# A change to a kernel

A Trainium2 kernel in raw Bass. Each change is traced through the code before it is run; then its result is given, and at the end why.

## The inputs

From the reference program:

~~~python
kernel_name = 'mk_cond_seq_d4_seqx_r8_f50ac7'
~~~

The reference program's inputs, by name, type and shape:

~~~text
x: float32 [2, 512, 128]
cond_1024: float32 [2, 128]
fside_BxSx3_0: float32 [2, 512, 3]
L0_cond_norm1_w: float32 [128]
L0_cond_qkv_w: float32 [384, 128]
L0_cond_q_norm_w: float32 [8]
L0_cond_k_norm_w: float32 [8]
L0_cond_proj_w: float32 [128, 128]
L0_cond_proj_b: float32 [128]
L0_cond_norm2_w: float32 [128]
L0_cond_w1: float32 [341, 128]
L0_cond_w3: float32 [341, 128]
L0_cond_w2: float32 [128, 341]
L0_cond_ada_w: float32 [768, 128]
L0_cond_ada_b: float32 [768]
L1_cond_Wqkv: float32 [128, 384]
L1_cond_Wproj: float32 [128, 128]
L1_cond_bproj: float32 [128]
L1_cond_W1: float32 [128, 512]
L1_cond_b1: float32 [512]
L1_cond_W2: float32 [512, 128]
L1_cond_b2: float32 [128]
L1_cond_g1: float32 [128]
L1_cond_be1: float32 [128]
L1_cond_g2: float32 [128]
L1_cond_be2: float32 [128]
L1_cond_Wada: float32 [128, 768]
L1_cond_bada: float32 [768]
L2_cond_wq: float32 [128, 128]
L2_cond_wk: float32 [32, 128]
L2_cond_wv: float32 [32, 128]
L2_cond_wo: float32 [128, 128]
L2_cond_w1: float32 [512, 128]
L2_cond_b1: float32 [512]
L2_cond_w2: float32 [128, 512]
L2_cond_b2: float32 [128]
L2_cond_wc: float32 [768, 128]
L2_cond_bc: float32 [768]
L3_cond_ada_w: float32 [128, 768]
L3_cond_ada_b: float32 [768]
L3_cond_ssm_w1: float32 [128, 128]
L3_cond_ssm_b1: float32 [128]
L3_cond_ssm_w2: float32 [128, 128]
L3_cond_ssm_b2: float32 [128]
L3_cond_ff_w1: float32 [128, 256]
L3_cond_ff_b1: float32 [256]
L3_cond_ff_w2: float32 [256, 128]
L3_cond_ff_b2: float32 [128]
~~~

## The kernel

This version passes the check below. Parts that the changes do not touch are left out, as marked.

~~~python
from contextlib import ExitStack
import concourse.bass as bass
from concourse import mybir
B, N, D = 2, 512, 128
LAYERS = 4
ATT_LAYERS = 3
H, HD = 16, 8
R = 4
# ... lines 9 to 14 stand in the diff
VW = 32
SCALE = float(HD) ** -0.5
NEG = -1e30
HID0 = 341
HID_TILES = [3, 4, 4, 2]
EPS = [1e-6, 1e-5, 1e-5, 1e-6]
# ... lines 21 to 25 left out
MODB0, NW0, NB0, HB0 = 0, 16, 24, 32
# ... lines 27 to 34 stand in the diff
Q = 4
def make_plan():
    plan = {}
    def put(point, *stage):
        plan.setdefault(point, []).append(stage)
        if stage[0] == "norm" and (stage[1], stage[3]) in BIAS_ROWS:
# ... lines 41 to 63 stand in the diff
            for i in range(HID_TILES[0]):
                p = put(p + 3, "swiglu", l, b, i)
# ... lines 66 to 70 left out
    def last_block(p, b):
# ... lines 72 to 74 left out
        p = put(p + 2, "ssm_out", 3, b)
        p = put(p + 2, "norm", 3, b, 1)
# ... lines 77 to 89 stand in the diff
    for l in range(1, LAYERS):
        put(base + 14 + 14 * l, "modcol", l)
        put(base + 16 + 14 * l, "gate", l)
    for a in range(N_ATT):
        l, b = divmod(a, B)
        for g in range(GROUPS):
            G = a * GROUPS + g
            put(base + Q * (4 * G + 4) + 2, "max_rows", G)
# ... lines 98 to 109 stand in the diff
PLAN = make_plan()
LAST_POINT = max(max(PLAN), Q * (LEAD + TICKS + LAG + 1)) + 1
def stages(name=None):
    out = [s for p in sorted(PLAN) for s in PLAN[p]]
    return [s[1:] for s in out if s[0] == name] if name else out
def spare_uses():
    out = []
    for s in stages():
        if s[0] in ("modcol", "gate", "fold", "max_rows", "hT", "oT", "out", "v", "q", "k", "ssm", "ssm_out"):
            out.append(s)
        elif s[0] == "qk_rows":
            out += [("q_rows", *s[1:]), ("k_rows", *s[1:])]
        elif s[0] == "swiglu":
            out += [("gate_half", *s[1:]), ("up_half", *s[1:])]
        elif s[0] == "up":
            out += [("up", *s[1:], i) for i in range(HID_TILES[s[1]])]
        elif s[0] == "down" and s[3] == 0:
            out.append(("down", *s[1:3]))
    return out
SPARE = {s: n for n, s in enumerate(spare_uses())}
assert len(SPARE) == len(spare_uses())
def order(name):
# ... lines 132 to 137 stand in the diff
    return min(128, HID0 - 128 * i) if l == 0 else 128
def program(nc, t_in, out):
    f32, bf16, i32 = mybir.dt.float32, mybir.dt.bfloat16, mybir.dt.int32
    ALU, ACT, AX = mybir.AluOpType, mybir.ActivationFunctionType, mybir.AxisListType
    ctx = ExitStack()
    with ctx:
        def sb(name, shape, dt=f32):
            return ctx.enter_context(nc.sbuf_tensor(name, shape, dt))
        def sem(name):
            return ctx.enter_context(nc.semaphore(name))
# ... lines 148 to 154 left out
        wout_g = [[sb(f"wout_g{l}", [128, D]), wout[l]] for l in range(LAYERS)]
# ... lines 156 to 159 left out
        cond = sb("cond", [128, B])
        cond_t = sb("cond_t", [128, B])
        cond_silu = sb("cond_silu", [128, B])
        cond_wide = sb("cond_wide", [128, 2, B, 128])
# ... lines 164 to 167 left out
        pos = sb("pos", [128, B * TT * 3])
        turns = sb("turns", [128, B * TT * 3])
        angle = sb("angle", [128, B * TT * 3])
        angle_c = sb("angle_c", [128, B * TT * 3])
        sin3 = sb("sin3", [128, B, TT, 3])
        cos3 = sb("cos3", [128, B, TT, 3])
        sin_w = sb("sin_w", [128, B, 2 * TT, 3 * H])
        cos_w = sb("cos_w", [128, B, 2 * TT, 3 * H])
        ident = sb("ident", [128, 128])
# ... lines 177 to 183 stand in the diff
        msq = sb("msq", [128, TT])
        ve = sb("ve", [128, TT])
        rstd = sb("rstd", [128, TT])
        xn = sb("xn", [128, TT, D])
        hT = sb("hT", [128, N])
        hidden = sb("hidden", [128, 4, N])
        tanh_a = sb("tanh_a", [128, N])
# ... lines 191 to 196 stand in the diff
        kx = [sb(f"kx{b}", [128, H, N], bf16) for b in range(B)]
        vx = [sb(f"vx{b}", [128, TT * H, VW]) for b in range(B)]
# ... lines 199 to 201 left out
        max_rows = sb("max_rows", [3 * R, 2, N], bf16)
        probs = sb("probs", [128, 8, N])
        o_sb = sb("o_sb", [128, 2, N])
# ... lines 205 to 215 stand in the diff
        ld_qkv = [sem(f"ld_qkv{l}") for l in range(ATT_LAYERS)]
        ld_w = [sem(f"ld_w{l}") for l in range(LAYERS)]
# ... lines 218 to 223 stand in the diff
        cond_tanh = sem("cond_tanh")
        cond_ready = sem("cond_ready")
        mod_ready = sem("mod_ready")
        gated_ready = sem("gated_ready")
        angles_ready = sem("angles_ready")
        sines_ready = sem("sines_ready")
        spare_full = [sem(f"spare_full{i}") for i in range(2)]
        spare_free = [sem(f"spare_free{i}") for i in range(2)]
        xb_ready = sem("xb_ready")
        var_ready = sem("var_ready")
        rstd_ready = sem("rstd_ready")
# ... lines 235 to 242 stand in the diff
        lo_ready = sem("lo_ready")
        sp_terms = [sem(f"sp_terms{b}") for b in range(B)]
        pool_terms = [sem(f"pool_terms{b}") for b in range(B)]
        smax_full = sem("smax_full")
        smax_free = sem("smax_free")
# ... lines 248 to 250 left out
        exp_done = sem("exp_done")
# ... lines 252 to 257 stand in the diff
        def wait_full(eng, *use):
            n = SPARE[use]
            eng.wait_ge(spare_full[n % 2], n // 2 + 1)
        def full(*use):
            return spare_full[SPARE[use] % 2]
        def free(*use):
            return spare_free[SPARE[use] % 2]
        def wait_taken(eng, *use):
            n = SPARE[use]
            eng.wait_ge(spare_free[n % 2], n // 2 + 1)
        def wait_free(pe, *use):
            n = SPARE[use]
            if n >= 2:
                pe.wait_ge(spare_free[n % 2], n // 2)
        def att(a):
            l, b = divmod(a, B)
            return l, b
        def max_keys(l, qt):
            return 128 * (qt + 1) if CAUSAL[l] else N
# ... lines 277 to 284 left out
            return max_tick(tick - LAG - 1, None)
# ... lines 286 to 300 stand in the diff
                    sp.dma_start(wqkv[l][:, :, :], t_in[f"wqkv{l}"].rearrange("p (c f) -> p c f", f=D)).then_inc(ld_qkv[l], 16)
                else:
                    sp.dma_start(wssm[:, :], t_in["wssm"]).then_inc(ld_w[l], 16)
                sp.dma_start(wout[l][:, :], t_in[f"wout{l}"]).then_inc(ld_w[l], 16)
                sp.dma_start(wup[l][:, :], t_in[f"wup{l}"]).then_inc(ld_w[l], 16)
                sp.dma_start(wdown[l][:, :, :], t_in[f"wdown{l}"].rearrange("(t p) f -> p t f", p=128)).then_inc(ld_w[l], 16)
            def max_rows_out(G):
                a, g = divmod(G, GROUPS)
# ... lines 309 to 335 stand in the diff
                        sp.dma_start(out[b].rearrange("(t p) f -> p t f", p=128), x[b][:, :, :]).then_inc(stored, 16)
# ... lines 337 to 348 stand in the diff
                               base=0, pattern=[[-1, 128]], channel_multiplier=1)
            pool.affine_select(out=mask_s[:, :], in_=mask_s[:, :], compare_op=ALU.is_ge, fill=NEG,
# ... lines 351 to 360 stand in the diff
                if l == 0:
                    pool.wait_ge(ld_small, 16 * 4)
# ... lines 363 to 374 left out
                last.then_inc(gated_ready, 1)
# ... lines 376 to 400 stand in the diff
                        i = int(s[0] == "k_mid")
                        n = 2 * (s[1] * B + s[2]) + i
# ... lines 403 to 410 stand in the diff
        def _(act):
            act.dma_start(cond[:, :], t_in["cond"]).then_inc(ld_cond, 16)
            act.dma_start(pos[:, :].rearrange("p (b t c) -> p b t c", b=B, c=3)[:, 0],
                          t_in["pos"][0].rearrange("(t p) c -> p t c", p=128)).then_inc(ld_small, 16)
            act.dma_start(pos[:, :].rearrange("p (b t c) -> p b t c", b=B, c=3)[:, 1],
# ... lines 416 to 427 stand in the diff
                    return
                a, g, kt, v = it
                l, b = att(a)
                j = R * v + r
                n = N - first_query(l, kt)
# ... lines 433 to 439 stand in the diff
                    return
# ... lines 441 to 445 left out
            def stage(s):
                if s[0] == "max_rows":
                    G = s[1]
                    wait_full(act, *s)
                    if G >= 2:
# ... lines 451 to 456 stand in the diff
                    act.wait_ge(mod_ready, MODS[(l,)] + 1)
                    nc.scalar.activation(hT[:, :], bank(*s)[:, :], ACT.Identity, bias=mod_shift[:, l, w, b:b + 1],
                                         scale=mod_scale[:, l, w, b:b + 1]).then_inc(free(*s), 1)
                elif s[0] == "oT":
# ... lines 461 to 471 stand in the diff
                    wait_taken(act, "k" if i else "q", s[1], s[2])
                    nc.scalar.activation(parts[i][:, 1, :], rest[i], ACT.Copy).then_inc(mid_ready, 1)
                elif s[0] == "v":
                    wait_full(act, *s)
                    act.wait_ge(consts_ready, 1 + B)
                    nc.scalar.activation(vx[s[2]][:, :, 0:HD], bank(*s)[:, :].rearrange("p (c d) -> p c d", d=HD),
                                         ACT.Copy).then_inc(free(*s), 1)
                elif s[0] == "swiglu":
                    k = hid_rows(0, s[3])
                    wait_full(act, "gate_half", *s[1:])
                    nc.scalar.activation(tanh_a[0:k, :], bank("gate_half", *s[1:])[0:k, :], ACT.Tanh,
                                         scale=0.5).then_inc(tanh_ready, 1)
                elif s[0] == "up":
# ... lines 485 to 503 left out
        def _(dve):
            steps = [0]
            def link(ins):
# ... lines 507 to 536 stand in the diff
                for wide, three in ((sin_w, sin3), (cos_w, cos3)):
# ... lines 538 to 544 left out
            def maxima(tick, r):
# ... lines 546 to 550 left out
                i = R * t + r
# ... lines 552 to 558 stand in the diff
                    if G >= 2:
                        wait_full(dve, "max_rows", G - 2)
# ... lines 561 to 565 left out
                    link(nc.vector.tensor_copy(part[0], m3))
# ... lines 567 to 586 stand in the diff
                if l == 0:
                    link(nc.vector.tensor_tensor(msq[:, :], mv[:, :, 0], mv[:, :, 0], ALU.mult))
                    nc.vector.scalar_tensor_tensor(ve[:, :], msq[:, :], EPS[l], mv[:, :, 1], ALU.add,
                                                   ALU.add).then_inc(var_ready, 1)
                else:
                    nc.vector.tensor_scalar(ve[:, :], mv[:, :, 1], EPS[l], None, ALU.add).then_inc(var_ready, 1)
            def stage(s):
# ... lines 594 to 599 stand in the diff
                        col[:, MODB0 + 4 * l:MODB0 + 4 * l + 4].rearrange("p (c a) -> p c a", a=1).to_broadcast([128, 4, B]),
                        ALU.add).then_inc(free(*s), 1)
# ... lines 602 to 608 left out
                elif s[0] == "gate":
# ... lines 610 to 614 left out
                    for b in range(B):
                        last = nc.vector.tensor_tensor(
# ... lines 617 to 630 stand in the diff
                        prev = [h for h, k in HTS.items() if k == n - 1][0]
                        wait_full(dve, "hT", *prev)
                    for t in range(TT):
                        if l == 0:
                            last = nc.vector.tensor_scalar(xn[:, t, :], x[b][:, t, :], rstd[:, t:t + 1], None, ALU.mult)
# ... lines 636 to 650 stand in the diff
                            qk[:, i, :].rearrange("p (t d h) -> p t d h", d=HD, h=H),
                            bank(name, *s[1:])[:, :].rearrange("p (t d h) -> p t d h", d=HD, h=H),
                            rs.to_broadcast([128, TT, HD, H]), ALU.mult)
                        last.then_inc(free(name, *s[1:]), 1)
# ... lines 655 to 681 left out
                elif s[0] == "fold":
# ... lines 683 to 691 left out
                    nc.vector.tensor_tensor(
# ... lines 693 to 704 stand in the diff
                    nc.vector.scalar_tensor_tensor(tanh_a[0:k, :], tanh_a[0:k, :], 1.0, bank("gate_half", *s[1:])[0:k, :],
                                                   ALU.add, ALU.mult).then_inc(free("gate_half", *s[1:]), 1)
                    wait_taken(dve, "gate_half", *s[1:])
                    wait_full(dve, "up_half", *s[1:])
                    nc.vector.scalar_tensor_tensor(hidden[0:k, s[3], :], tanh_a[0:k, :], 0.5, bank("up_half", *s[1:])[0:k, :],
                                                   ALU.mult, ALU.mult).then_inc(free("up_half", *s[1:]), 1)
# ... lines 711 to 716 left out
        def _(pe):
            mm = nc.tensor.matmul
            def scores_for_max(tick, r):
# ... lines 720 to 727 left out
                if t % ATT_TICKS == 0 and r == 0:
                    pe.wait_ge(sp_terms[b], 16 * 12 * (l + 1))
# ... lines 730 to 741 stand in the diff
                if it is None:
# ... lines 743 to 745 left out
                j = R * v + r
# ... lines 747 to 760 stand in the diff
# ... lines 761 to 771 left out
                for r in range(R):
                    last = mm(o_acc[VW * r:VW * r + VW, q0:N], vx[b][:, H * kt + R * g + r, :],
                              probs[:, (R * v + r) % 8, 0:N - q0], start=kt == 0, stop=kt == TT - 1)
                last.then_inc(pv_done, 1)
            def stage(s):
                if s[0] == "modcol":
                    l = s[1]
                    c = cond if l == 0 else cond_silu
# ... lines 780 to 814 left out
                elif s[0] == "oT":
                    for g in range(GROUPS):
                        wait_taken(pe, "fold", GROUPS * (s[1] * B + s[2]) + g)
                    wait_free(pe, *s)
                    for t in range(TT):
# ... lines 820 to 830 stand in the diff
                    l, b = s[1:]
                    wait_taken(pe, "oT", *s[1:])
# ... lines 833 to 841 stand in the diff
# ... lines 842 to 889 left out
                elif s[0] == "ssm":
# ... lines 891 to 893 left out
                    mm(bank(*s)[:, :], wssm[:, :], hT[:, :], start=True, stop=True).then_inc(full(*s), 1)
                elif s[0] == "ssm_out":
                    wait_taken(pe, "ssm", 3, s[2])
# ... lines 897 to 905 stand in the diff
                    if t == 0:
                        for i in range(HID_TILES[l]):
                            wait_taken(pe, "up_half" if l == 0 else "up", l, b, i)
                        pe.wait_ge(gated_ready, l + 1)
                        wait_free(pe, *use)
                    for i in range(HID_TILES[l]):
# ... lines 912 to 919 stand in the diff
# ... lines 920 to 930 left out
    turned = np.arange(D).reshape(H, HD).T.reshape(D)
# ... lines 932 to 941 left out
    rows = [v["L0_cond_proj_b"], v["L1_cond_bproj"], v["L1_cond_b2"], v["L2_cond_b2"], v["L3_cond_ssm_b2"],
            v["L3_cond_ff_b2"]]
# ... lines 944 to 961 left out
    t_in = {k: nc.dram_tensor(f"in_{k}", a.shape, mybir.dt.float32, kind="ExternalInput").ap() for k, a in arrays.items()}
# ... lines 963 to 966 left out
~~~

## The check

Each version is built for the chip and then run in the instruction-level simulator with its race detector on. The run must end, and the outputs must be finite and agree with the reference within bounds. A version can fail by a data race, a semaphore race, a deadlock, NaN or inf, wrong values, a read of memory that it has not written, or a refusal by the build. The simulator fills memory that was never written with NaN and refuses most reads of bytes that still belong to an earlier tile.

## Change 1, to the kernel above

~~~diff
--- before.py
+++ after.py
@@ -9,6 +9,7 @@
 GROUPS = H // R
 TT = N // 128
 TERMS = 9
+NEWTON_STEPS = 3
 TERM_ROWS = TERMS * HD
 MAX_ROWS = 3
 ROWS = TERM_ROWS + MAX_ROWS
@@ -27,8 +28,13 @@
 HID_BIAS = {1: HB0, 2: HB0 + 4, 3: HB0 + 9}
 SSM_BIAS = HB0 + 8
 COL_VECS = HB0 + 11
+MAX_BANKS = 3
+ST_BANKS = 2
+NORM_GAP = 2
+HT_GAP = 2
+PARTS_GAP = 3
 LAG = 6
-LEAD = 6
+LEAD = 5
 ATT_TICKS = GROUPS * TT
 N_ATT = ATT_LAYERS * B
 TICKS = N_ATT * ATT_TICKS
@@ -41,23 +47,24 @@
             if stage[1]:
                 put(point, "bias", *stage[1:])
         return point
-    def pre(p, l, b, gap):
-        p = put(p + gap, "hT", l, b, 0)
-        if l == 0:
-            p = put(p + gap, "qk_rows", l, b)
-            p = put(p + 2 * gap, "qk_scale", l, b)
-            put(p + 2, "v", l, b)
-            p = put(p + 2 * gap, "rope", l, b)
-            p = put(p + 2 * gap, "q", l, b)
-            p = put(p, "k", l, b)
-        else:
-            p = put(p + gap, "q", l, b)
-            p = put(p, "k", l, b)
+    def rows(p, b):
+        put(p, "norm", 0, b, 0)
+        put(p + 1, "hT", 0, b, 0)
+        put(p + 2, "qk_rows", 0, b)
+        put(p + 3, "qk_scale", 0, b)
+        put(p + 4, "v", 0, b)
+        return put(p + 5, "rope", 0, b)
+    def parts(p, l, b):
+        put(p, "q", l, b)
+        put(p, "k", l, b)
+        put(p, "q_terms", l, b, 0)
         p = put(p + 1, "q_mid", l, b)
         p = put(p, "k_mid", l, b)
+        for i in range(1, 3):
+            put(p + 3 * i - 1, "q_terms", l, b, i)
+        put(p + 8, "k_low_terms", l, b)
         if l:
             p = put(p + 2, "v", l, b)
-        p = put(p, "terms", l, b)
         return p
     def mlp(p, l, b, gap):
         if l == 0:
@@ -77,13 +84,16 @@
         p = put(p + 2, "hT", 3, b, 1)
         p = mlp(p, 3, b, 2)
         put(p, "store", b)
-    put(0, "modcol", 0)
-    put(1, "norm", 0, 0, 0)
-    put(4, "spread")
-    pre(2, 0, 0, 2)
+    put(0, "stats", 0)
+    put(1, "modcol", 0)
+    put(2, "angles")
+    put(2, "spread")
+    parts(rows(0, 0) + 1, 0, 0)
     base = Q * LEAD
-    put(base, "norm", 0, 1, 0)
-    pre(base, 0, 1, 3)
+    put(8, "stats", 1)
+    rows(8, 1)
+    parts(base + PARTS_GAP, 0, 1)
+    put(base + 3, "condition")
     put(base + 22, "gate", 0)
     for b in range(B):
         put(base + 23, "bias", 0, b, 0)
@@ -98,12 +108,13 @@
             p = put(base + Q * (4 * G + LAG + 5), "fold", G)
         p = put(p + 1, "oT", l, b)
         p = put(p + 2, "out", l, b)
-        p = put(p + 1, "norm", l, b, 1)
-        p = put(p + 2, "hT", l, b, 1)
+        p = put(p + NORM_GAP, "norm", l, b, 1)
+        p = put(p + HT_GAP, "hT", l, b, 1)
         p = mlp(p, l, b, 1)
         if l + 1 < ATT_LAYERS:
-            p = put(p + 1, "norm", l + 1, b, 0)
-            pre(p, l + 1, b, 1)
+            p = put(p + NORM_GAP, "norm", l + 1, b, 0)
+            p = put(p + HT_GAP, "hT", l + 1, b, 0)
+            parts(p + 1, l + 1, b)
         else:
             last_block(p, b)
     return plan
@@ -132,6 +143,10 @@
     return {s: n for n, s in enumerate(stages(name))}
 NORMS = order("norm")
 HTS = order("hT")
+OUTPUTS = {}
+for _s in stages():
+    if _s[0] in ("out", "ssm_out") or (_s[0] == "down" and _s[3] == 0):
+        OUTPUTS[_s[:3]] = len(OUTPUTS)
 MODS = order("modcol")
 BIASED = stages("bias")
 def hid_rows(l, i):
@@ -177,7 +192,8 @@
         ident16 = sb("ident16", [128, 128], bf16)
         mask_s = sb("mask_s", [128, 128], bf16)
         mask_t = sb("mask_t", [128, 128], bf16)
-        minus_half = sb("minus_half", [128, 2 * TT * H])
+        ones3 = sb("ones3", [MAX_ROWS, N], bf16)
+        minus_half = sb("minus_half", [128, TT])
         x = [sb(f"x{b}", [128, TT, D]) for b in range(B)]
         bn = sb("bn", [128, TT, 6])
         mv = sb("mv", [128, TT, 2])
@@ -191,6 +207,7 @@
         qk = sb("qk", [128, 2, N])
         ss = sb("ss", [128, 2 * TT * H])
         qk_rs = sb("qk_rs", [128, 2 * TT * H])
+        newton = sb("newton", [128, 2 * TT * H])
         parts = [sb(f"{n}_parts", [128, 3, N], bf16) for n in "qk"]
         rest = [qk[:, 0, :], qk[:, 1, :]]
         qx = [sb(f"qx{b}", [128, H, N], bf16) for b in range(B)]
@@ -205,11 +222,11 @@
         rden = sb("rden", [128, TT, R])
         o_rows = sb("o_rows", [128, TT, D])
         oT = sb("oT", [128, N])
-        smax = [ctx.enter_context(nc.psum_tensor(f"smax{i}", [128, N], f32)) for i in range(2)]
-        st = [ctx.enter_context(nc.psum_tensor(f"st{i}", [128, N], f32)) for i in range(3)]
+        smax = [ctx.enter_context(nc.psum_tensor(f"smax{i}", [128, N], f32)) for i in range(MAX_BANKS)]
+        st = [ctx.enter_context(nc.psum_tensor(f"st{i}", [128, N], f32)) for i in range(ST_BANKS)]
         o_acc = ctx.enter_context(nc.psum_tensor("o_acc", [128, N], f32))
         spare = [ctx.enter_context(nc.psum_tensor(f"spare{i}", [128, N], f32)) for i in range(2)]
-        ld_x = sem("ld_x")
+        ld_x = [sem(f"ld_x{b}") for b in range(B)]
         ld_cond = sem("ld_cond")
         ld_small = sem("ld_small")
         ld_ada = [sem(f"ld_ada{l}") for l in range(LAYERS)]
@@ -218,6 +235,7 @@
         identity_ready = sem("identity_ready")
         consts_ready = sem("consts_ready")
         ones_ready = sem("ones_ready")
+        ones_laid = sem("ones_laid")
         pool_step = sem("pool_step")
         dve_step = sem("dve_step")
         act_step = sem("act_step")
@@ -235,8 +253,6 @@
         xn_ready = sem("xn_ready")
         tanh_ready = sem("tanh_ready")
         sq_ready = sem("sq_ready")
-        ss_ready = sem("ss_ready")
-        qk_rs_ready = sem("qk_rs_ready")
         qk_ready = sem("qk_ready")
         hi_ready = sem("hi_ready")
         mid_ready = sem("mid_ready")
@@ -252,6 +268,7 @@
         pv_done = sem("pv_done")
         o_ready = sem("o_ready")
         stored = sem("stored")
+        output_tile = sem("output_tile")
         W_LOADS = [4, 3, 3, 4]
         def bank(*use):
             return spare[SPARE[use] % 2]
@@ -286,15 +303,19 @@
         block = ctx.enter_context(nc.Block())
         @block.sync
         def _(sp):
-            sp.dma_start(x[0][:, :, :], t_in["x"][0].rearrange("(t p) f -> p t f", p=128)).then_inc(ld_x, 16)
+            sp.dma_start(x[0][:, :, :], t_in["x"][0].rearrange("(t p) f -> p t f", p=128)).then_inc(ld_x[0], 16)
             sp.dma_start(wada[0][:, :, :], t_in["wada0"].rearrange("p (c f) -> p c f", f=D)).then_inc(ld_ada[0], 16)
             sp.dma_start(row[:, :], bass.AP(tensor=t_in["row_vecs"].tensor, offset=0,
                                                ap=[[0, 128], [1, ROW_VECS]])).then_inc(ld_small, 16)
-            sp.dma_start(x[1][:, :, :], t_in["x"][1].rearrange("(t p) f -> p t f", p=128)).then_inc(ld_x, 16)
+            sp.dma_start(x[1][:, :, :], t_in["x"][1].rearrange("(t p) f -> p t f", p=128)).then_inc(ld_x[1], 16)
             sp.dma_start(wout[0][:, :], t_in["wout0"]).then_inc(ld_w[0], 16)
             sp.dma_start(wup0[:, :, :], t_in["wup0"].rearrange("p (c f) -> p c f", f=HID0)).then_inc(ld_w[0], 16)
             sp.dma_start(wdown[0][:, 0:2, :], t_in["wdown0"][0:256, :].rearrange("(t p) f -> p t f", p=128)).then_inc(ld_w[0], 16)
             sp.dma_start(wdown[0][0:HID0 - 256, 2, :], t_in["wdown0"][256:HID0, :]).then_inc(ld_w[0], 16)
+            sp.wait_ge(ones_ready, 1)
+            for b in range(B):
+                sp.dma_start(kx[b][TERM_ROWS:ROWS, :, :],
+                             ones3[:, :].rearrange("p (a n) -> p a n", a=1).to_broadcast([MAX_ROWS, H, N])).then_inc(ones_laid, 16)
             def load_layer(l):
                 sp.dma_start(wada[l][:, :, :], t_in[f"wada{l}"].rearrange("p (c f) -> p c f", f=D)).then_inc(ld_ada[l], 16)
                 if l < ATT_LAYERS:
@@ -309,27 +330,27 @@
                 wait_taken(sp, "max_rows", G)
                 sp.dma_start(qx[att(a)[1]][TERM_ROWS:ROWS, R * g:R * g + R, :],
                              max_rows[:, G % 2, :]).then_inc(max_loaded[G % 2], 16)
-            def terms_out(l, b):
-                n = 2 * (l * B + b)
-                for i, made in enumerate((hi_ready, mid_ready, lo_ready)):
-                    sp.wait_ge(made, n + 1)
-                    for j in range(3):
-                        r0 = HD * (3 * i + j)
-                        sp.dma_start(qx[b][r0:r0 + HD, :, :], parts[0][:, i, :]).then_inc(sp_terms[b], 16)
-                sp.wait_ge(lo_ready, n + 2)
-                sp.wait_ge(ones_ready, b + 1)
+            def q_terms(l, b, i):
+                sp.wait_ge((hi_ready, mid_ready, lo_ready)[i], 2 * (l * B + b) + 1)
+                for j in range(3):
+                    r0 = HD * (3 * i + j)
+                    sp.dma_start(qx[b][r0:r0 + HD, :, :], parts[0][:, i, :]).then_inc(sp_terms[b], 16)
+            def k_low_terms(l, b):
+                sp.wait_ge(lo_ready, 2 * (l * B + b) + 2)
                 for i in range(3):
                     r0 = HD * (3 * i + 2)
                     sp.dma_start(kx[b][r0:r0 + HD, :, :], parts[1][:, 2, :]).then_inc(sp_terms[b], 16)
-            loads = {Q * LEAD: 1, Q * LEAD + 1: 2, Q * LEAD + 2: 3}
+            loads = {Q * LEAD + 8: 1, Q * LEAD + 16: 2, Q * LEAD + 24: 3}
             for p in range(LAST_POINT):
                 if p in loads:
                     load_layer(loads[p])
                 for s in PLAN.get(p, []):
                     if s[0] == "max_rows":
                         max_rows_out(s[1])
-                    elif s[0] == "terms":
-                        terms_out(*s[1:])
+                    elif s[0] == "q_terms":
+                        q_terms(*s[1:])
+                    elif s[0] == "k_low_terms":
+                        k_low_terms(*s[1:])
                     elif s[0] == "store":
                         b = s[1]
                         wait_taken(sp, "down", 3, b)
@@ -337,12 +358,12 @@
             sp.wait_ge(stored, 16 * B)
         @block.gpsimd
         def _(pool):
-            pool.memset(minus_half[:, :], -0.5)
+            pool.memset(minus_half[:, :], -0.5).then_inc(pool_step, 1)
             pool.memset(ident[:, :], 0.0)
             pool.memset(ident16[:, :], 0.0)
             pool.memset(mask_s[:, :], 0.0)
             pool.memset(mask_t[:, :], 0.0).then_inc(pool_step, 1)
-            pool.wait_ge(pool_step, 1)
+            pool.wait_ge(pool_step, 2)
             pool.affine_select(out=ident[:, :], in_=ident[:, :], compare_op=ALU.not_equal, fill=1.0,
                                base=0, pattern=[[-1, 128]], channel_multiplier=1).then_inc(identity_ready, 1)
             pool.affine_select(out=ident16[:, :], in_=ident16[:, :], compare_op=ALU.not_equal, fill=1.0,
@@ -351,10 +372,11 @@
                                base=0, pattern=[[-1, 128]], channel_multiplier=1)
             pool.affine_select(out=mask_t[:, :], in_=mask_t[:, :], compare_op=ALU.is_ge, fill=NEG,
                                base=0, pattern=[[1, 128]], channel_multiplier=-1).then_inc(consts_ready, 1)
-            for b in range(B):
-                pool.memset(vx[b][:, :, :], 0.0).then_inc(pool_step, 1)
-                pool.wait_ge(pool_step, 2 + b)
-                pool.memset(vx[b][:, :, HD:HD + 1], 1.0).then_inc(consts_ready, 1)
+            def around_v():
+                for b in range(B):
+                    pool.memset(vx[b][:, :, :], 0.0).then_inc(pool_step, 1)
+                    pool.wait_ge(pool_step, 3 + b)
+                    pool.memset(vx[b][:, :, HD:HD + 1], 1.0).then_inc(consts_ready, 1)
             def gated(l):
                 wait_taken(pool, "gate", l)
                 pool.wait_ge(ld_w[l], 16 * W_LOADS[l])
@@ -376,25 +398,21 @@
             def add_bias(u, n):
                 l, b, w = u
                 pool.wait_ge(gated_ready, l + 1)
-                pool.wait_ge(xn_ready, n + 1)
+                pool.wait_ge(xn_ready, TT * (n + 1))
                 pool.tensor_tensor(x[b][:, :, :], x[b][:, :, :],
                                    bias_g[(l, w)][:, b:b + 1, :].to_broadcast([128, TT, D]), ALU.add).then_inc(xb_ready, 1)
-            def k_terms(l, b):
-                n = 2 * (l * B + b)
-                pool.wait_ge(ones_ready, b + 1)
-                for j, made in enumerate((hi_ready, mid_ready)):
-                    pool.wait_ge(made, n + 2)
-                    for i in range(3):
-                        r0 = HD * (3 * i + j)
-                        pool.dma_start(kx[b][r0:r0 + HD, :, :], parts[1][:, j, :]).then_inc(pool_terms[b], 16)
+            def k_terms(l, b, j):
+                pool.wait_ge((hi_ready, mid_ready)[j], 2 * (l * B + b) + 2)
+                for i in range(3):
+                    r0 = HD * (3 * i + j)
+                    pool.dma_start(kx[b][r0:r0 + HD, :, :], parts[1][:, j, :]).then_inc(pool_terms[b], 16)
             for p in range(LAST_POINT):
                 for s in PLAN.get(p, []):
-                    if s[0] == "norm":
+                    if s == ("angles",):
+                        around_v()
+                    elif s[0] == "norm":
                         pool.wait_ge(var_ready, NORMS[s[1:]] + 1)
-                        pool.tensor_tensor(rstd[:, :], ve[:, :], minus_half[:, 0:TT], ALU.pow).then_inc(rstd_ready, 1)
-                    elif s[0] == "qk_scale":
-                        pool.wait_ge(ss_ready, s[2] + 1)
-                        pool.tensor_tensor(qk_rs[:, :], ss[:, :], minus_half[:, :], ALU.pow).then_inc(qk_rs_ready, 1)
+                        pool.tensor_tensor(rstd[:, :], ve[:, :], minus_half[:, :], ALU.pow).then_inc(rstd_ready, 1)
                     elif s[0] == "gate":
                         gated(s[1])
                     elif s[0] in ("q_mid", "k_mid"):
@@ -403,8 +421,8 @@
                         pool.wait_ge(mid_ready, n + 1)
                         pool.tensor_tensor(parts[i][:, 2, :], rest[i], parts[i][:, 1, :],
                                            ALU.subtract).then_inc(lo_ready, 1)
-                    elif s[0] == "terms":
-                        k_terms(*s[1:])
+                    if s[0] in ("k", "k_mid"):
+                        k_terms(s[1], s[2], int(s[0] == "k_mid"))
                     elif s[0] == "bias":
                         add_bias(s[1:], NORMS[s[1:]])
         @block.scalar
@@ -416,12 +434,6 @@
                           t_in["pos"][1].rearrange("(t p) c -> p t c", p=128)).then_inc(ld_small, 16)
             act.dma_start(col[:, :], t_in["col_vecs"]).then_inc(ld_small, 16)
             act.dma_start(wqkv[0][:, :, :], t_in["wqkv0"].rearrange("p (c f) -> p c f", f=D)).then_inc(ld_qkv[0], 16)
-            act.wait_ge(angles_ready, 1)
-            nc.scalar.activation(sin3[:, :, :, :].rearrange("p b t c -> p (b t c)"), angle[:, :], ACT.Sin)
-            nc.scalar.activation(cos3[:, :, :, :].rearrange("p b t c -> p (b t c)"), angle_c[:, :],
-                                 ACT.Sin).then_inc(sines_ready, 1)
-            act.wait_ge(ld_cond, 16)
-            nc.scalar.activation(cond_t[:, :], cond[:, :], ACT.Tanh, scale=0.5).then_inc(cond_tanh, 1)
             def exps(tick, r):
                 it = prob_tick(tick)
                 if it is None:
@@ -433,7 +445,7 @@
                 act.wait_ge(st_full, j + 1)
                 if r == 0 and v >= 2:
                     act.wait_ge(pv_done, v - 1)
-                nc.scalar.activation(probs[:, j % 8, 0:n], st[j % 3][:, 0:n], ACT.Exp, scale=SCALE).then_inc(exp_done, 1)
+                nc.scalar.activation(probs[:, j % 8, 0:n], st[j % ST_BANKS][:, 0:n], ACT.Exp, scale=SCALE).then_inc(exp_done, 1)
             def take_o(tick):
                 it = pv_tick(tick)
                 if it is None or it[2] != TT - 1:
@@ -451,6 +463,14 @@
                         act.wait_ge(max_loaded[G % 2], 16 * (G // 2))
                     nc.scalar.activation(max_rows[:, G % 2, :], bank(*s)[0:3 * R, 0:N // 2].bitcast(bf16),
                                          ACT.Copy).then_inc(free(*s), 1)
+                elif s[0] == "spread":
+                    act.wait_ge(angles_ready, 1)
+                    nc.scalar.activation(sin3[:, :, :, :].rearrange("p b t c -> p (b t c)"), angle[:, :], ACT.Sin)
+                    nc.scalar.activation(cos3[:, :, :, :].rearrange("p b t c -> p (b t c)"), angle_c[:, :],
+                                         ACT.Sin).then_inc(sines_ready, 1)
+                elif s[0] == "condition":
+                    act.wait_ge(ld_cond, 16)
+                    nc.scalar.activation(cond_t[:, :], cond[:, :], ACT.Tanh, scale=0.5).then_inc(cond_tanh, 1)
                 elif s[0] == "hT":
                     l, b, w = s[1:]
                     wait_full(act, *s)
@@ -461,11 +481,18 @@
                     wait_full(act, *s)
                     nc.scalar.activation(oT[:, :], bank(*s)[:, :], ACT.Copy).then_inc(free(*s), 1)
                 elif s[0] == "qk_rows":
+                    if s[2]:
+                        act.wait_ge(qk_ready, s[2])
                     for i, name in enumerate(("q_rows", "k_rows")):
                         wait_full(act, name, *s[1:])
                         nc.scalar.activation(hidden[:, i, :], bank(name, *s[1:])[:, :], ACT.Square).then_inc(sq_ready, 1)
                 elif s[0] in ("q", "k"):
                     wait_full(act, *s)
+                    a = s[1] * B + s[2]
+                    if a and s[0] == "q":
+                        lb, bb = att(a - 1)
+                        act.wait_ge(sp_terms[bb], 16 * 12 * (lb + 1))
+                        act.wait_ge(pool_terms[bb], 16 * 6 * (lb + 1))
                     nc.scalar.activation(parts[int(s[0] == "k")][:, 0, :], bank(*s)[:, :], ACT.Copy).then_inc(hi_ready, 1)
                 elif s[0] in ("q_mid", "k_mid"):
                     i = int(s[0] == "k_mid")
@@ -507,30 +534,29 @@
                 steps[0] += 1
                 ins.then_inc(dve_step, 1)
                 dve.wait_ge(dve_step, steps[0])
-            def ones_rows(b):
-                nc.vector.memset(kx[b][64:96, :, :].rearrange("p h n -> p (h n)").bitcast(i32),
-                                 0x3F803F80).then_inc(ones_ready, 1)
-            dve.wait_ge(ld_cond, 16)
-            nc.vector.tensor_copy(cond_wide[:, 0, :, :], cond[:, :].rearrange("p (b a) -> p b a", a=1).to_broadcast([128, B, 128]))
-            dve.wait_ge(ld_small, 16 * 4)
-            TWO_PI = (6.28125, 0.0019340515136718750, 1.25563182796e-06)
-            link(nc.vector.tensor_scalar(turns[:, :], pos[:, :], 0.15915494309189535, None, ALU.mult))
-            link(nc.vector.tensor_scalar(turns[:, :], turns[:, :], 12582912.0, None, ALU.add))
-            link(nc.vector.tensor_scalar(turns[:, :], turns[:, :], -12582912.0, None, ALU.add))
-            link(nc.vector.scalar_tensor_tensor(angle[:, :], turns[:, :], -TWO_PI[0], pos[:, :], ALU.mult, ALU.add))
-            link(nc.vector.scalar_tensor_tensor(angle[:, :], turns[:, :], -TWO_PI[1], angle[:, :], ALU.mult, ALU.add))
-            link(nc.vector.scalar_tensor_tensor(angle[:, :], turns[:, :], -TWO_PI[2], angle[:, :], ALU.mult, ALU.add))
-            link(nc.vector.tensor_scalar(angle[:, :], angle[:, :], 3.1415925, -3.1415925, ALU.min, ALU.max))
-            link(nc.vector.tensor_scalar(angle_c[:, :], angle[:, :], -1.0, None, ALU.mult))
-            link(nc.vector.tensor_tensor(angle_c[:, :], angle_c[:, :], angle[:, :], ALU.max))
-            nc.vector.tensor_scalar(angle_c[:, :], angle_c[:, :], -1.0, 1.5707963267948966, ALU.mult,
-                                    ALU.add).then_inc(angles_ready, 1)
-            ones_rows(0)
-            dve.wait_ge(cond_tanh, 1)
-            link(nc.vector.scalar_tensor_tensor(cond_silu[:, :], cond_t[:, :], 1.0, cond[:, :], ALU.add, ALU.mult))
-            link(nc.vector.tensor_scalar(cond_silu[:, :], cond_silu[:, :], 0.5, None, ALU.mult))
-            nc.vector.tensor_copy(cond_wide[:, 1, :, :], cond_silu[:, :].rearrange("p (b a) -> p b a", a=1)
-                                  .to_broadcast([128, B, 128])).then_inc(cond_ready, 1)
+            nc.vector.memset(ones3[:, :], 1.0).then_inc(ones_ready, 1)
+            def angles():
+                dve.wait_ge(ld_small, 16 * 4)
+                TWO_PI = (6.28125, 0.0019340515136718750, 1.25563182796e-06)
+                link(nc.vector.tensor_scalar(turns[:, :], pos[:, :], 0.15915494309189535, None, ALU.mult))
+                link(nc.vector.tensor_scalar(turns[:, :], turns[:, :], 12582912.0, None, ALU.add))
+                link(nc.vector.tensor_scalar(turns[:, :], turns[:, :], -12582912.0, None, ALU.add))
+                link(nc.vector.scalar_tensor_tensor(angle[:, :], turns[:, :], -TWO_PI[0], pos[:, :], ALU.mult, ALU.add))
+                link(nc.vector.scalar_tensor_tensor(angle[:, :], turns[:, :], -TWO_PI[1], angle[:, :], ALU.mult, ALU.add))
+                link(nc.vector.scalar_tensor_tensor(angle[:, :], turns[:, :], -TWO_PI[2], angle[:, :], ALU.mult, ALU.add))
+                link(nc.vector.tensor_scalar(angle[:, :], angle[:, :], 3.1415925, -3.1415925, ALU.min, ALU.max))
+                link(nc.vector.tensor_scalar(angle_c[:, :], angle[:, :], -1.0, None, ALU.mult))
+                link(nc.vector.tensor_tensor(angle_c[:, :], angle_c[:, :], angle[:, :], ALU.max))
+                nc.vector.tensor_scalar(angle_c[:, :], angle_c[:, :], -1.0, 1.5707963267948966, ALU.mult,
+                                        ALU.add).then_inc(angles_ready, 1)
+            def condition():
+                dve.wait_ge(ld_cond, 16)
+                nc.vector.tensor_copy(cond_wide[:, 0, :, :], cond[:, :].rearrange("p (b a) -> p b a", a=1).to_broadcast([128, B, 128]))
+                dve.wait_ge(cond_tanh, 1)
+                link(nc.vector.scalar_tensor_tensor(cond_silu[:, :], cond_t[:, :], 1.0, cond[:, :], ALU.add, ALU.mult))
+                link(nc.vector.tensor_scalar(cond_silu[:, :], cond_silu[:, :], 0.5, None, ALU.mult))
+                nc.vector.tensor_copy(cond_wide[:, 1, :, :], cond_silu[:, :].rearrange("p (b a) -> p b a", a=1)
+                                      .to_broadcast([128, B, 128])).then_inc(cond_ready, 1)
             def spread_angles():
                 dve.wait_ge(sines_ready, 1)
                 last = None
@@ -552,7 +578,7 @@
                 G = t // TT
                 dve.wait_ge(smax_full, i + 1)
                 ins = nc.vector.tensor_reduce(nmax[:, G % 2, R * qt + r:R * qt + r + 1],
-                                              smax[i % 2][:, 0:max_keys(l, qt)], AX.X, ALU.max, negate=True)
+                                              smax[i % MAX_BANKS][:, 0:max_keys(l, qt)], AX.X, ALU.max, negate=True)
                 ins.then_inc(smax_free, 1)
                 if qt == TT - 1 and r == R - 1:
                     dve.wait_ge(smax_free, i + 1)
@@ -567,20 +593,31 @@
                     link(nc.vector.tensor_tensor(rr3, m3, part[0], ALU.subtract))
                     link(nc.vector.tensor_copy(part[1], rr3))
                     nc.vector.tensor_tensor(part[2], rr3, part[1], ALU.subtract).then_inc(nmax_ready, 1)
-            def update(u, *use):
-                l, b, w = u
-                wait_full(dve, *use)
-                if u in BIASED:
-                    dve.wait_ge(xb_ready, BIASED.index(u) + 1)
-                nc.vector.tensor_tensor(x[b][:, :, :], bank(*use)[:, :].rearrange("p (t f) -> p t f", f=D),
-                                        x[b][:, :, :], ALU.add).then_inc(free(*use), 1)
-                wait_taken(dve, *use)
-                if l < 3 or w == 0:
-                    statistics(l + w, b)
+            def update_tile(use, w, t):
+                _, l, b = use
+                if t == 0 and (l, b, w) in BIASED:
+                    dve.wait_ge(xb_ready, BIASED.index((l, b, w)) + 1)
+                if t == TT - 1:
+                    wait_full(dve, *use)
+                else:
+                    dve.wait_ge(output_tile, (TT - 1) * OUTPUTS[use] + t + 1)
+                ins = nc.vector.tensor_tensor(x[b][:, t, :], bank(*use)[:, D * t:D * t + D], x[b][:, t, :], ALU.add)
+                if t == TT - 1:
+                    ins.then_inc(free(*use), 1)
+                    wait_taken(dve, *use)
+                else:
+                    link(ins)
+                if l + w < LAYERS:
+                    last = nc.vector.bn_stats(bn[:, t, :], x[b][:, t, :])
+                    if t == TT - 1:
+                        link(last)
+                        variance(l + w)
             def statistics(l, b):
                 for t in range(TT):
                     last = nc.vector.bn_stats(bn[:, t, :], x[b][:, t, :])
                 link(last)
+                variance(l)
+            def variance(l):
                 for t in range(TT):
                     last = nc.vector.bn_aggr(mv[:, t, :], bn[:, t, :])
                 link(last)
@@ -594,6 +631,8 @@
                 if s[0] == "modcol":
                     l = s[1]
                     wait_full(dve, *s)
+                    if l == 0:
+                        dve.wait_ge(ld_small, 16 * 4)
                     m = mod[:, l, :, :, :]
                     nc.vector.tensor_tensor(
                         m.rearrange("p w c b -> p (w c) b"), bank(*s)[:, 0:8].rearrange("p (c b) -> p c b", b=B),
@@ -617,14 +656,17 @@
                             gates[:, :, b, :], bank(*s)[:, :].rearrange("p (w b f) -> p w b f", w=2, b=B)[:, :, b, :],
                             row[:, g0:g0 + 2 * D].rearrange("p (w f) -> p w f", f=D), ALU.add)
                     last.then_inc(free(*s), 1)
+                elif s[0] == "stats":
+                    dve.wait_ge(ld_x[s[1]], 16)
+                    statistics(0, s[1])
+                elif s[0] == "angles":
+                    angles()
                 elif s[0] == "spread":
                     spread_angles()
-                    ones_rows(1)
+                elif s[0] == "condition":
+                    condition()
                 elif s[0] == "norm":
                     l, b, w = s[1:]
-                    if l == 0 and w == 0:
-                        dve.wait_ge(ld_x, 32)
-                        statistics(0, b)
                     n = NORMS[s[1:]]
                     dve.wait_ge(rstd_ready, n + 1)
                     if n:
@@ -636,15 +678,24 @@
                         else:
                             last = nc.vector.tensor_scalar(xn[:, t, :], x[b][:, t, :], mv[:, t, 0:1], rstd[:, t:t + 1],
                                                            ALU.subtract, ALU.mult)
-                    last.then_inc(xn_ready, 1)
+                        last.then_inc(xn_ready, 1)
                 elif s[0] == "qk_rows":
                     dve.wait_ge(sq_ready, 2 * (s[2] + 1))
                     sq = hidden[:, 0:2, :].rearrange("p i (t d h) -> p (i t) h d", d=HD, h=H)
                     link(nc.vector.tensor_reduce(ss[:, :].rearrange("p (c h) -> p c h", h=H), sq, AX.X, ALU.add))
-                    nc.vector.tensor_scalar(ss[:, :], ss[:, :], 1.0 / HD, EPS[0], ALU.mult, ALU.add).then_inc(ss_ready, 1)
+                    link(nc.vector.tensor_scalar(ss[:, :], ss[:, :], 1.0 / HD, EPS[0], ALU.mult, ALU.add))
+                    bits = qk_rs[:, :].bitcast(i32)
+                    link(nc.vector.tensor_scalar(bits, ss[:, :].bitcast(i32), 1, None, ALU.logical_shift_right))
+                    link(nc.vector.tensor_scalar(bits, bits, -1.0, float(0x5F3759DF), ALU.mult, ALU.add))
+                    link(nc.vector.tensor_scalar(ss[:, :], ss[:, :], -0.5, None, ALU.mult))
+                    for _ in range(NEWTON_STEPS):
+                        link(nc.vector.tensor_tensor(newton[:, :], qk_rs[:, :], qk_rs[:, :], ALU.mult))
+                        link(nc.vector.tensor_tensor(newton[:, :], newton[:, :], ss[:, :], ALU.mult))
+                        link(nc.vector.scalar_tensor_tensor(qk_rs[:, :], newton[:, :], 1.5, qk_rs[:, :], ALU.add, ALU.mult))
                 elif s[0] == "qk_scale":
-                    dve.wait_ge(qk_rs_ready, s[2] + 1)
                     last = None
+                    if s[2]:
+                        dve.wait_ge(lo_ready, 2 * s[2])
                     for i, name in enumerate(("q_rows", "k_rows")):
                         rs = qk_rs[:, 64 * i:64 * i + 64].rearrange("p (t a h) -> p t a h", a=1, h=H)
                         last = nc.vector.tensor_tensor(
@@ -693,12 +744,11 @@
                         o_rows[:, :, R * HD * g:R * HD * (g + 1)].rearrange("p t (r d) -> p t r d", d=HD),
                         o[:, :, :, 0:HD], rden[:, :, :].rearrange("p t (r a) -> p t r a", a=1).to_broadcast([128, TT, R, HD]),
                         ALU.mult).then_inc(free(*s), 1)
-                elif s[0] == "out":
-                    update((s[1], s[2], 0), *s)
-                elif s[0] == "ssm_out":
-                    update((3, s[2], 0), *s)
-                elif s[0] == "down" and s[3] == TT - 1:
-                    update((s[1], s[2], 1), "down", s[1], s[2])
+                elif s[0] in ("out", "ssm_out"):
+                    for t in range(TT):
+                        update_tile(s, 0, t)
+                elif s[0] == "down":
+                    update_tile(s[:3], 1, s[3])
                 elif s[0] == "swiglu":
                     k = hid_rows(0, s[3])
                     dve.wait_ge(tanh_ready, s[2] * HID_TILES[0] + s[3] + 1)
@@ -730,12 +780,12 @@
                     pe.wait_ge(pool_terms[b], 16 * 6 * (l + 1))
                     if a == 0:
                         pe.wait_ge(consts_ready, 1)
-                if i >= 2:
-                    pe.wait_ge(smax_free, i - 1)
-                last = mm(smax[i % 2][:, 0:n], qx[b][0:TERM_ROWS, h, 128 * qt:128 * qt + 128], kx[b][0:TERM_ROWS, h, 0:n],
+                if i >= MAX_BANKS:
+                    pe.wait_ge(smax_free, i - MAX_BANKS + 1)
+                last = mm(smax[i % MAX_BANKS][:, 0:n], qx[b][0:TERM_ROWS, h, 128 * qt:128 * qt + 128], kx[b][0:TERM_ROWS, h, 0:n],
                           start=True, stop=not CAUSAL[l])
                 if CAUSAL[l]:
-                    last = mm(smax[i % 2][:, n - 128:n], ident16[:, :], mask_s[:, :], start=False, stop=True)
+                    last = mm(smax[i % MAX_BANKS][:, n - 128:n], ident16[:, :], mask_s[:, :], start=False, stop=True)
                 last.then_inc(smax_full, 1)
             def scores_turned(tick, r):
                 it = prob_tick(tick)
@@ -747,14 +797,16 @@
                 h = R * g + r
                 G = v // TT
                 q0 = first_query(l, kt)
+                if v == 0 and r == 0:
+                    pe.wait_ge(ones_laid, 16 * B)
                 if kt == 0 and r == 0:
                     pe.wait_ge(max_loaded[G % 2], 16 * (G // 2 + 1))
-                if j >= 3:
-                    pe.wait_ge(exp_done, j - 2)
-                last = mm(st[j % 3][:, 0:N - q0], kx[b][0:ROWS, h, 128 * kt:128 * kt + 128], qx[b][0:ROWS, h, q0:N],
+                if j >= ST_BANKS:
+                    pe.wait_ge(exp_done, j - ST_BANKS + 1)
+                last = mm(st[j % ST_BANKS][:, 0:N - q0], kx[b][0:ROWS, h, 128 * kt:128 * kt + 128], qx[b][0:ROWS, h, q0:N],
                           start=True, stop=not CAUSAL[l])
                 if CAUSAL[l]:
-                    last = mm(st[j % 3][:, 0:128], ident16[:, :], mask_t[:, :], start=False, stop=True)
+                    last = mm(st[j % ST_BANKS][:, 0:128], ident16[:, :], mask_t[:, :], start=False, stop=True)
                 last.then_inc(st_full, 1)
             def times_v(tick):
                 it = pv_tick(tick)
@@ -820,11 +872,11 @@
                         last = nc.tensor.transpose(bank(*s)[:, 128 * t:128 * t + 128], o_rows[:, t, :], ident[:, :])
                     last.then_inc(full(*s), 1)
                 elif s[0] == "hT":
-                    pe.wait_ge(xn_ready, HTS[s[1:]] + 1)
                     if HTS[s[1:]] == 0:
                         pe.wait_ge(identity_ready, 1)
                     wait_free(pe, *s)
                     for t in range(TT):
+                        pe.wait_ge(xn_ready, TT * HTS[s[1:]] + t + 1)
                         last = nc.tensor.transpose(bank(*s)[:, 128 * t:128 * t + 128], xn[:, t, :], ident[:, :])
                     last.then_inc(full(*s), 1)
                 elif s[0] == "out":
@@ -833,9 +885,8 @@
                     pe.wait_ge(gated_ready, l + 1)
                     wait_free(pe, *s)
                     for t in range(TT):
-                        last = mm(bank(*s)[:, D * t:D * t + D], oT[:, 128 * t:128 * t + 128], wout_g[l][b][:, :],
-                                  start=True, stop=True)
-                    last.then_inc(full(*s), 1)
+                        mm(bank(*s)[:, D * t:D * t + D], oT[:, 128 * t:128 * t + 128], wout_g[l][b][:, :],
+                           start=True, stop=True).then_inc(full(*s) if t == TT - 1 else output_tile, 1)
                 elif s[0] == "qk_rows":
                     l, b = s[1:]
                     wait_taken(pe, "hT", l, b, 0)
@@ -897,9 +948,8 @@
                     pe.wait_ge(gated_ready, 4)
                     wait_free(pe, *s)
                     for t in range(TT):
-                        last = mm(bank(*s)[:, D * t:D * t + D], hidden[:, 0, 128 * t:128 * t + 128], wout_g[3][s[2]][:, :],
-                                  start=True, stop=True)
-                    last.then_inc(full(*s), 1)
+                        mm(bank(*s)[:, D * t:D * t + D], hidden[:, 0, 128 * t:128 * t + 128], wout_g[3][s[2]][:, :],
+                           start=True, stop=True).then_inc(full(*s) if t == TT - 1 else output_tile, 1)
                 elif s[0] == "down":
                     l, b, t = s[1:]
                     use = ("down", l, b)
@@ -912,8 +962,7 @@
                         k = hid_rows(l, i)
                         last = mm(bank(*use)[:, D * t:D * t + D], hidden[0:k, i, 128 * t:128 * t + 128],
                                   wdown_g[l][b][0:k, i, :], start=i == 0, stop=i == HID_TILES[l] - 1)
-                    if t == TT - 1:
-                        last.then_inc(full(*use), 1)
+                    last.then_inc(full(*use) if t == TT - 1 else output_tile, 1)
             for p in range(LAST_POINT):
                 tick, q = divmod(p, Q)
                 scores_for_max(tick, q)
~~~

### Trace

1. The diff, in order.
 - Constants: `NEWTON_STEPS`, `MAX_BANKS = 3`, `ST_BANKS = 2`, the gaps, and `LEAD` from 6 to 5.
 - Plan: `pre` is split into `rows` and `parts`. `terms` becomes `q_terms` and `k_low_terms`. `stats`, `angles` and `condition` become stages.
 - `OUTPUTS` numbers each output use.
 - Buffers: `ones3`, `newton`, a smaller `minus_half`, three `smax` banks, two `st` banks.
 - Semaphores: `ld_x` per batch, `ones_laid`, `output_tile`. `ss_ready` and `qk_rs_ready` are removed.
 - SP: ones laid by DMA, and term copies split.
 - Pool: `pool_step` counts, `around_v`, and `k_terms` per part.
 - ACT: sines and tanh become stages, with new waits in `qk_rows` and `q`.
 - DVE: `update_tile`, Newton rsqrt, `xn_ready` per tile.
 - PE: modulo constants, `ones_laid`, `xn_ready` per tile, and `output_tile` per output tile.

2. PSUM space. 3 `smax` + 2 `st` + `o_acc` + 2 `spare` = 8 tensors of `[128, 512]` fp32, 2 KiB each. That is all 8 banks and no more. SBUF growth is 512 B for `newton` and 1 KiB for `ones3`, while `minus_half` shrinks from 512 B to 16 B.

3. Do the rotating banks release correctly? For `smax`, i=3 waits `smax_free >= 1`, the release of i=0 in bank 0, and i=4 waits 2. For `st`, j=2 waits `exp_done >= 1` and j=3 waits 2. The readers use `i % MAX_BANKS` and `j % ST_BANKS`. Both rotations agree.

4. Start order. Point 0 holds `stats 0` then `norm`. Point 1 holds `modcol 0` then `hT`. Point 2 holds `angles`, `spread`, `qk_rows`. DVE waits `ld_x[0] >= 16`, makes `ve`, and increments `var_ready`. Pool's norm waits 1 and returns `rstd_ready`. ACT's `hT` waits `mod_ready`, which DVE gives at point 1. `modcol` now waits `ld_small >= 64` itself, and the four loads (row, two pos, col) give 64. `spread` on ACT waits `angles_ready`, which DVE posts in `angles`, put before `spread`. No cycle appears.

5. Pool counts. The first memset gives `pool_step` 1 and the `mask_t` memset gives 2; `wait_ge(pool_step, 2)` covers all five memsets, `minus_half` included. `around_v` waits 3, then 4, after one increment each. `consts_ready` still reaches 3 for ACT's `1 + B`.

6. Ones rows. The old memset covered `kx` rows 64 to 95; rows 72 to 74 now come from `ones3`. SP waits `ones_ready >= 1`, which the DVE memset posts. The two DMAs give 32, and `pe.wait_ge(ones_laid, 16 * B)` stands before the first `kx[b][0:ROWS]` read. The maxima read rows below 72 only, filled by terms. All rows have a writer.

7. Terms. `sp_terms` gains 9 from q and 3 from low k, so 16*12 stands. `pool_terms` gains 3 at `k` and 3 at `k_mid`, so 16*6 stands. Can `parts` be overwritten while copied? ACT at `q` of a waits both full totals for a-1. For a=1, `q` is at point 23, whereas batch 0 places `q` at 6, mid at 7, q copies at 9 and 12, and `k_low_terms` at 15. The waited-for copies are issued earlier, so no wait cycle follows.

8. Batch 1 rows at 8 to 13 share `hidden`, `qk`, `ss` and `qk_rs`. ACT waits `qk_ready >= 1` before squaring into `hidden`. DVE waits `lo_ready >= 2` before writing `qk`, after Pool's last read of `rest`. `rope` is unprinted, so its increment count is not visible here. `ss` and `qk_rs` now live on DVE alone, every step linked.

9. Newton. With x = ss / HD + eps, the bits are shifted by one, then negated and added to 0x5F3759DF in fp32, rounding low bits of a mere guess. `ss` becomes -x/2, then y = (−x y²/2 + 1.5) y runs three times. This converges well inside fp32 tolerance. The Trainium skill's VectorE page gives fp32 arithmetic for integers, exact only below 2^24; the rounding harms only the seed.

10. `xn_ready` per tile: norm n posts 4n+1 to 4n+4. PE waits `TT * HTS + t + 1` and Pool waits `TT * (n + 1)`. Transposes write their bank while DVE writes SBUF, so no PSUM is shared there.

11. `output_tile` counts. Use 0 posts 1, 2, 3 and then `full`. DVE waits 1, 2, 3, then `wait_full`. Use 1 posts 4, 5, 6 and DVE waits `3*1 + t + 1` = 4, 5, 6. Could outputs of two batches interleave? One attention item spans 16 ticks, 64 points, while a chain of out, norm, hT and mlp takes fewer. The mlp body is partly unprinted, but the numbering looks sound. Each tile's data is complete before its read.

12. Is the bank free of the PE when DVE reads a tile? In `out`, PE runs `mm(bank(*s)[:, D * t:D * t + D], ...)` for t = 0, 1, 2, 3 with no wait between them. When t=0 completes, `output_tile` becomes 1 and DVE starts `tensor_tensor(x[b][:, 0, :], bank(*use)[:, 0:128], ...)`. At that time PE writes columns 128 to 255 of the same 2 KiB bank, on all 128 partitions. Columns are disjoint, but bank and quadrants are equal.

13. Does any line order those? Matmul t=1 follows t=0 on PE alone. DVE's read follows t=0 alone. `free(*use)` is posted only at t=3, and `wait_free` concerns an earlier use. DVE read of tile 0 against PE write of tile 1 has no order either way. A middle trip, t=1 read against t=2 write, is the same; at t=3 `wait_full` means PE has finished. The old code waited for `full` before any read, and that exclusion is gone.

14. `down` repeats it: the t=1 matmuls at the next point wait for nothing DVE posts about tile 0. `ssm_out` repeats the `out` pattern. The Trainium skill's PSUM page says a TensorE write and a VectorE read on one bank and quadrant collide even at disjoint columns, and that guarding must be per bank, not per address. This closes against the change.

15. After the update: tiles 0 to 2 are linked, tile 3 is waited by `wait_taken`, and `bn_stats` of tile 3 is linked before `bn_aggr`. The store waits the last `free`, so `x` is complete.

16. Weighing: spaces, counts, start order and term copies hold in the printed lines. The first unguarded access is layer 0's `out`, where VectorE reads the spare bank while TensorE writes its next columns. The forecast is a PSUM bank conflict; the remaining doubt is whether the detector judges by bank or by byte, since by bytes nothing printed overlaps.

Verdict before the run: it fails with a data race (chance of passing: 42 in 100).

### Result

The version failed with a data race.

~~~text
PsumBankConflict: PSUM bank conflict (core 0): DVE READ(spare0) and the earlier PE WRITE(spare0) both use PSUM bank 6, partitions 0-31, and nothing orders them: the earlier instruction is PE instruction #360 and engine DVE is only synchronized with PE instructions through #357.
Prior Instruction I-4115 :  PE Matmult out=[dt.float32@spare0_set+384:[[512, 128], [1, 128]]] in=[dt.float32@wout_g0_set:[[128, 128], [1, 128]], dt.float32@oT_set+384:[[512, 128], [1, 128]]] start_tensor_calc=True stop_tensor_calc=True tile_size=(128, 128) tile_position=(0, 0)  update:S[spare_full0]++1
Current Instruction I-2147 : DVE TensorTensor wait:S[output_tile]>=1 out=[dt.float32@x0_set:[[512, 128], [1, 128]]] in=[dt.float32@spare0_set:[[512, 128], [1, 128]], dt.float32@x0_set:[[512, 128], [1, 128]]] op=AluOpType.add  update:S[dve_step]++1
~~~

## Trying a fix

Steps 12 to 14 found this. DVE I-2147 waits `output_tile` >= 1 and reads `spare0`, bank 6, knowing PE only through #357; #360, the last `out` matmul, is unordered. DVE must await `full` first; `down` must therefore update at its last stage.

~~~diff
--- before.py
+++ after.py
@@ -598,8 +598,6 @@
                 if t == 0 and (l, b, w) in BIASED:
                     dve.wait_ge(xb_ready, BIASED.index((l, b, w)) + 1)
-                if t == TT - 1:
+                if t == 0:
                     wait_full(dve, *use)
-                else:
-                    dve.wait_ge(output_tile, (TT - 1) * OUTPUTS[use] + t + 1)
                 ins = nc.vector.tensor_tensor(x[b][:, t, :], bank(*use)[:, D * t:D * t + D], x[b][:, t, :], ALU.add)
                 if t == TT - 1:
@@ -748,6 +746,7 @@
                     for t in range(TT):
                         update_tile(s, 0, t)
-                elif s[0] == "down":
-                    update_tile(s[:3], 1, s[3])
+                elif s[0] == "down" and s[3] == TT - 1:
+                    for t in range(TT):
+                        update_tile(s[:3], 1, t)
                 elif s[0] == "swiglu":
                     k = hid_rows(0, s[3])
~~~

`full` comes from the fourth tile's last matmul, so every PE write to the bank precedes all four DVE reads in `out`, `ssm_out` and `down`. Waiting at `down` stage 3 avoids stalling DVE three points early. `output_tile` is still incremented, but nobody waits on it; `full` and `free` counts stay. The remaining risk is a second fault in later layers or left-out lines that the early stop hid. Chance of passing: 80 in 100.

The patched version failed with a data race.

~~~text
RaceCondition: Single-core race (core 0)
WRITE(tanh_a) without proper synchronization with prior op READ(tanh_a) which is DVE instruction #282, but this WRITE is only synchronized with DVE instructions through #281.
Prior Instruction I-2192 : DVE TensorScalarPtr wait:S[spare_full0]>=18 out=[dt.float32@hidden_set:[[2048, 128], [1, 512]]] in=[dt.float32@tanh_a_set:[[512, 128], [1, 512]], 0.5, dt.float32@spare0_set:[[512, 128], [1, 512]]] op0=AluOpType.mult reverse0=False op1=AluOpType.mult reverse1=False apply_transpose=False is_tensor_scalar_addr=False is_scalar_tensor_tensor=True is_tensor_tensor_scan=False negate_second_output=False  update:S[spare_free0]++1
[cut]
~~~

### A second try, on top of the first

The bank conflict is gone, and a race it hid now shows. The prior READ, DVE #282 (I-2192), is the `up_half` product of `swiglu`, waiting `spare_full0` >= 18; the writer of `tanh_a` knows DVE only through #281. The message is cut before the writer, which is likely ACT's Tanh of the next `swiglu`. That Tanh waits only `gate_half` full. The next `gate_half` is two uses later on the same bank, so `wait_free` covers the previous `gate_half` product, not the `up_half` product. No printed line orders that last read. The two-bank `smax` wait likely did so through maxima; `i - MAX_BANKS + 1` asks for one release fewer. ACT must await the previous `up_half` itself. For tile 0 PE's `down` already waits on every `up_half` of the earlier batch.

~~~diff
--- before.py
+++ after.py
@@ -506,4 +506,6 @@
                 elif s[0] == "swiglu":
                     k = hid_rows(0, s[3])
+                    if s[3]:
+                        wait_taken(act, "up_half", s[1], s[2], s[3] - 1)
                     wait_full(act, "gate_half", *s[1:])
                     nc.scalar.activation(tanh_a[0:k, :], bank("gate_half", *s[1:])[0:k, :], ACT.Tanh,
~~~

The `free` of `up_half` is posted by the very DVE instruction that reads `tanh_a`, so the next Tanh now follows it. The counts are unchanged, and a later `free` on that bank follows PE's `wait_free`. DVE's earlier product needs only the earlier Tanh and earlier PE work, so no cycle appears. The risk is another order that the old `smax` rotation gave by chance, perhaps in the unprinted `up` or `fold` lines. Chance of passing: 72 in 100.

The patched version passed the check.

The check accepts both patches together, though not run on a chip. Each missing order is supplied, so both faults are cured. Given up is the overlap of the adds with the matmuls of one output; `output_tile` and `OUTPUTS` are left unused and could go. "The next `gate_half` is two uses later" holds only where no other spare use, such as `max_rows`, falls between. That the old `smax` wait gave the order was not tested. The second message is cut before its writer; that it is ACT's Tanh is read from the code, and the pass with that one wait added bears it out.

## Why change 1 failed

PSUM is guarded by bank and quadrant, not by column: the Trainium skill's PSUM page gives this rule. Before the change a single `full` increment after t=3 held DVE back until the PE had left the bank.

The second rule concerns SBUF: the engine that rewrites a buffer must be ordered behind its last reader. Tanh writes `tanh_a`, and the `up_half` product reads it last, so a release posted by the earlier `gate_half` product is too early. Before the change no printed line made ACT wait for that read directly. The order was incidental, likely through the PE's wait on the two-bank `smax` rotation.

A chip can be harmed by the first fault too: by the same page a TensorE write and a VectorE read at once on one bank and quadrant raise `PSUM_COLLISION`, at disjoint columns too, and the reader mostly gets wrong data. Whether this pair overlaps in time on a chip is not run.

The trace in hindsight. The forecast was right about the first fault, and steps 12 and 13 decided it. The message names the t=3 write as its pair, which their reasoning covers. Step 14's "at the next point" and step 11's spacing of the mlp chain rest on left-out plan lines, and step 8 says that `rope` is unprinted. The result settles step 16's doubt: between two engines in PSUM the detector judges by bank and partitions, not by bytes.

The trace missed the second fault. Step 3 checked that each `smax` bank is released before its reuse, but not which other accesses the tighter two-bank wait may have kept in order, and no step followed `tanh_a`. The patched version passed with the Newton seed and the term copies as the change wrote them, so under this check neither is at fault.

To carry over. When one completion signal for a PSUM bank is split into per-tile signals so that VectorE can start early, check whether TensorE still writes any column of that bank and quadrant; disjoint columns do not separate the two engines. When a rotation gains a bank, its wait asks for one release fewer, so check also which unrelated buffers that wait kept in order.
